# A change to a kernel

A Trainium2 kernel in raw Bass. Each change is traced through the code before it is run; then its result is given, and at the end why.

## The kernel

This version passes the check below. Parts that the changes do not touch are left out, as marked.

~~~python
from contextlib import ExitStack
import concourse.bass as bass
from concourse import mybir
F32 = mybir.dt.float32
BF16 = mybir.dt.bfloat16
I32 = mybir.dt.int32
U8 = mybir.dt.uint8
U32 = mybir.dt.uint32
ALU = mybir.AluOpType
ACT = mybir.ActivationFunctionType
AX = mybir.AxisListType.X
ds = bass.ds
P = 128
D = 128
# ... lines 15 to 17 left out
NPAD = NT * P
NLAST = N - (NT - 1) * P
TC = 7
NCH = NT // TC
CW = TC * P
GC = 14
GE = GC * P
NG = -(-E // GE)
SL = 4
# ... lines 27 to 31 left out
ACCW = NPAD + P
FAR = 1000000
KCAP = -(-(NG * NT) // P) * P
KT = KCAP // P
NOBASE = 8000000.0
EPS = 1e-5
# ... lines 38 to 54 left out
    def __init__(self, eng, sem, per_turn=0, turn=0):
        self.eng, self.sem, self.n, self.base = eng, sem, 0, turn * per_turn
    def step(self, ins):
        ins.then_inc(self.sem, 1)
        self.n += 1
        self.eng.wait_ge(self.sem, self.base + self.n)
def passed(eng, tick):
    eng.sem_inc(tick, 1)
def over(ap, n):
    return ap.unsqueeze(2).to_broadcast([ap.shape[0], ap.shape[1], n])
def rows(ap, n):
    return ap.unsqueeze(1).to_broadcast([ap.shape[0], n, ap.shape[1]])
def build(nc, x, xT, src, dst, edge_type, edge_weight, edge_attr, wpack, mats, rowpack, colpack, out):
    V = nc.vector
# ... lines 69 to 86 left out
    def sb(ctx, name, shape, dt=F32):
        return ctx.enter_context(nc.sbuf_tensor(name, shape, dt))
    def ps(ctx, name, shape):
        return ctx.enter_context(nc.psum_tensor(name, shape, F32))
    in_stage = []
    def sems(prefix, names):
        made = [nc.alloc_semaphore(name=f"{prefix}_{n}") for n in names.split()]
        in_stage.extend(made)
        return made
# ... lines 96 to 99 left out
    with ExitStack() as whole:
        tick = whole.enter_context(nc.semaphore("tick"))
        X = sb(whole, "X", [P, NPAD])
        HB = sb(whole, "HB", [P, NPAD])
        acc = sb(whole, "acc", [P, ACCW])
# ... lines 105 to 115 left out
        bias = sb(whole, "bias", [P, 11, D])
        bcol = sb(whole, "bcol", [P, 32])
        deg = sb(whole, "deg", [P, 2, NT])
        dinv = sb(whole, "dinv", [P, NT])
# ... lines 120 to 128 left out
        S = sb(whole, "S", [P, NT, 2 * H])
# ... lines 130 to 133 left out
        B_L0, B_OUT, B_GAMMA, B_BETA, B_M1, B_U1, B_U2, B_LNG, B_LNB, B_M2, B_V = range(11)
# ... lines 135 to 146 left out
        with ExitStack() as ctx:
# ... lines 148 to 158 left out
            with nc.Block() as block:
# ... lines 160 to 197 left out
                def _(dve):
# ... lines 199 to 227 left out
                    own.step(V.tensor_copy(bias[:, B_V, :], sps[:, 384:512]))
# ... lines 229 to 233 left out
                mm = pe.transpose(out_ps[:, t * P:(t + 1) * P], in_sb[:, t * P:(t + 1) * P], ident[:])
            return mm
        def times(pe, out_ps, tiles_sb, w, width=D):
# ... lines 237 to 257 stand in the diff
            ctx.callback(end_stage)
            dstF = sb(ctx, "dstF", [P, NG * GC])
            near = sb(ctx, "near", [P, NG * GC])
            mm_ = acc[:, 4 * CW + NG * GC:][:, 0:2 * P].rearrange("p (a n) -> p a n", a=2)
            gm = sb(ctx, "gm", [P, 8])
            nwI = sb(ctx, "nwI", [P, 1], I32)
            upto = acc[:, 4 * CW + NG * GC:][:, 2 * P:3 * P]
            kk = sb(ctx, "kk", [P, KCAP])
            sel = sb(ctx, "sel", [P, KCAP])
# ... lines 267 to 279 left out
            iotas, mins, turned, nwin, cums, sels, itp, table, stored, chain, lastm, lastt, tcol, trow = sems(
                "items", "iotas mins turned nwin cums sels itp table stored chain lastm lastt tcol trow")
            wr = acc[:, 4 * CW:4 * CW + NG * GC]
            hp = ps(ctx, "hp", [P, 2, 1024])
            product, taken, split = sems("h", "product taken split")
# ... lines 285 to 403 left out
        with ExitStack() as ctx:
# ... lines 405 to 425 left out
            OJ = sb(ctx, "prep_OJ", [P, 2, GC, BK], BF16)
            OJF = sb(ctx, "prep_OJF", [P, 2, GC, 5, BK], BF16)
# ... lines 428 to 433 left out
            PS = ps(ctx, "prep_PS", [P, 8, 512])
# ... lines 435 to 439 left out
            TQ = 4
# ... lines 441 to 445 left out
            product, done, chain, final, turned, dsq, rooted, tidy, hscaled, stored, listed, filled, copied, cleared, over_ready = sems(
# ... lines 447 to 449 left out
            KEY_STEPS, RANK_STEPS, ADD_STEPS = 5, 8, 2
            STEPS = KEY_STEPS + RANK_STEPS + ADD_STEPS
            with nc.Block() as block:
# ... lines 453 to 507 left out
                def _(act):
# ... lines 509 to 511 left out
                    with act.Fori(0, n) as i:
                        for s in range(SL):
# ... lines 514 to 517 left out
                            for c in range(GC):
                                for f in range(2):
                                    ins = act.activation(OJF[:, par, c, f, :], OJ[:, par, c, :], ACT.Copy,
                                                         scale=fld[:, par, f, c:c + 1])
                            ins.then_inc(scaled, 1)
                    for q in range(NTQ):
                        t0, t1 = q * TQ, min((q + 1) * TQ, NT)
# ... lines 525 to 532 left out
                def _(dve):
# ... lines 534 to 615 left out
                    def weigh_keys(k, s):
# ... lines 617 to 619 left out
                        for a in range(3):
                            ins = V.tensor_tensor(out=halves(OJF[:, par, :, 2 + a, :]), in0=halves(OJ[:, par]),
# ... lines 622 to 686 left out
                def _(pe):
# ... lines 688 to 738 left out
                    mm.then_inc(turned, 1)
                    for q in range(NTQ):
                        if q >= 2:
                            pe.wait_ge(copied, q - 1)
                        for i in range(q * TQ, min((q + 1) * TQ, NT)):
                            b, a = 3 + q % 2 * 2 + (i - q * TQ) // 2, (i - q * TQ) % 2 * 2 * P
                            for f in range(2):
                                mm = pe.matmul(PS[0:NT, b, a + f * P:a + f * P + P], RECS[:, f, i * NT:(i + 1) * NT], identb[:],
# ... lines 747 to 751 left out
        def turns(eng, to, c, body):
            t0 = eng.value_load(to[0:1, ds(c, 1)], min_val=0, max_val=KCAP // SL)
            t1 = eng.value_load(to[0:1, ds(c + 1, 1)], min_val=0, max_val=KCAP // SL)
# ... lines 755 to 760 stand in the diff
            weighted, factored = rest == "weights", rest == "factors"
            with ExitStack() as ctx:
                ctx.callback(end_stage)
                G = sb(ctx, f"{name}_G", [P, sl, GC, D])
                OH = sb(ctx, f"{name}_OH", [P, 2, GC, P])
                idx = sb(ctx, f"{name}_idx", [P, NG * GC], I32)
                rid = sb(ctx, f"{name}_rid", [P, sl, GC], I32)
                nxt = sb(ctx, f"{name}_nxt", [1, sl, 4], I32)
# ... lines 769 to 779 stand in the diff
                items_in = sems(name, "items_in0 items_in1")
                idx_in, nxt_in, picked, added, product, oh_ready, chain, rows_ready, acc_ready, done = sems(
                    name, "idx_in nxt_in picked added product oh_ready chain rows_ready acc_ready done")
                if rest:
                    dst2 = sb(ctx, f"{name}_dst2", [P, NG * GC], I32)
                    dsts_in, = sems(name, "dsts_in")
                if weighted:
                    wgt = sb(ctx, f"{name}_wgt", [P, NG * GC])
                if factored:
                    exs = sb(ctx, f"{name}_exs", [P, sl, GC * H])
                    ex_in = sems(name, " ".join(f"ex_in{s}" for s in range(sl)))
                dst_of = dst2 if rest else dstI
                if attr:
                    at_ = sb(ctx, f"{name}_at", [P, sl, GC // 2, P])
                    ep = PS[:, 0:4].rearrange("p b (h n) -> p (b h) n", h=2)[:, 0:GC // 2]
                    attr_in = sems(name, " ".join(f"attr_in{s}" for s in range(sl)))
                    ep_ready, summed = sems(name, "ep_ready summed")
                run = stage(ctx, name, PS, buf, st, acc_ready, done)
                with nc.Block() as block:
                    @block.sync
                    def _(sp):
# ... lines 801 to 808 left out
                        with sp.Fori(0, n) as i:
# ... lines 810 to 812 left out
                            for s in range(sl):
                                k = i * sl + s
                                if s % hs == 0:
                                    sp.wait_ge(added, k + hs)
# ... lines 817 to 830 left out
                        run.sync(sp)
                    @block.scalar
                    def _(act):
                        def items(i):
                            for s in range(sl):
                                for h, cs in enumerate(steps):
                                    act.wait_ge(summed, (i * sl + s) * len(steps) + h + 1)
                                    part = G[:, s, cs.start:cs.stop]
# ... lines 839 to 848 stand in the diff
                                    turns(act, to, c, items)
                                run.scalar(act, c)
                    @block.gpsimd
                    def _(pool):
                        n = pool.value_load(to[0:1, NCH:NCH + 1], min_val=1, max_val=KCAP // sl)
                        with pool.Fori(0, n) as i:
                            for s in range(sl):
                                pool.wait_ge(picked, i * sl + s + 1)
                                pool.wait_ge(added, i * sl + s + 1)
# ... lines 858 to 865 left out
                    def _(dve):
                        dve.sem_inc(added, sl)
                        V.tensor_copy(count, iota_row[:].rearrange("p (a n) -> p a n", a=2)).then_inc(chain, 1)
                        first = 1
                        if not rest:
                            V.memset(acc[:], 0.0).then_inc(chain, 1)
# ... lines 872 to 882 left out
                        def items(i):
# ... lines 884 to 918 left out
                            for s in range(sl):
# ... lines 920 to 923 left out
                                col = dve.value_load(itm[0:1, s, 1:2], min_val=0, max_val=N - 1)
                                dve.wait_ge(product, k + 1)
                                dve.wait_ge(added, k + sl)
                                V.tensor_tensor(out=acc[:, ds(col, P)], in0=acc[:, ds(col, P)], in1=wp[s % 2],
                                                op=ALU.add).then_inc(added, 1)
                                passed(dve, tick)
                                pick(s)
# ... lines 931 to 951 stand in the diff
                            def attr_product(j):
                                s, h = j // len(steps), j % len(steps)
# ... lines 954 to 961 left out
                            for s in range(sl):
                                k = i * sl + s
                                for h, cs in enumerate(steps):
# ... lines 965 to 973 left out
                                    if h == 0:
                                        pe.wait_ge(oh_ready, k + 1)
                                        if factored:
                                            pe.wait_ge(rows_ready, k + 1)
                                        pe.wait_ge(added, k + sl - 1)
# ... lines 979 to 996 stand in the diff
                ctx.callback(end_stage)
                H3 = sb(ctx, f"{name}_H3", [P, 3, NB], BF16)
                if gcn:
                    recw = sb(ctx, f"{name}_recw", [P, NTP * NT])
                    rowsb = HB[:].bitcast(BF16).rearrange("p (a n) -> p a n", a=2)
# ... lines 1002 to 1014 left out
                rows_in = sems(name, "rows_in0 rows_in1")
                ex_in = sems(name, "ex_in0 ex_in1")
                chain, scaled, stored, part, rest, hotT, hotD, got, weighed, added, taken, back = sems(
                    name, "chain scaled stored part rest hotT hotD got weighed added taken back")
                listed, = sems(name, "listed")
                with nc.Block() as block:
                    @block.sync
                    def _(sp):
                        if gcn:
                            sp.wait_ge(rest, 2 * NCH)
                        else:
                            for c in range(NCH):
                                sp.wait_ge(scaled, c + 1)
                                sp.dma_start(heads_d[c * CW:(c + 1) * CW].rearrange("(t p) f -> p t f", p=P),
                                             tiles3(HB[:, c * CW:(c + 1) * CW])).then_inc(stored, 16)
# ... lines 1030 to 1057 left out
                    def _(dve):
# ... lines 1059 to 1116 left out
                        def body(n, begun, units=W2):
                            for v in range(units):
                                hot(n, v)
                                if v:
                                    weigh(n, v - 1)
                                elif begun:
                                    weigh(n - 1, W2 - 1)
                                target_hot(n, v)
# ... lines 1125 to 1144 left out
                    def _(pe):
# ... lines 1146 to 1156 left out
                        def adds(n, v):
# ... lines 1158 to 1165 left out
                            mm.then_inc(added, 1)
                        def body(n, begun, units=W2):
                            for v in range(units):
                                fetch(n, v)
                                if v:
                                    adds(n, v - 1)
                                elif begun:
                                    adds(n - 1, W2 - 1)
# ... lines 1174 to 1183 left out
        def banks(PS, b, n=CW):
            return PS[:, b:b + 2].rearrange("p a n -> p (a n)")[:, 0:n]
        HW_ = CW // 2
        def transformer(ctx, name, l, PS, node_tile, bank=0):
            tb = sb(ctx, f"{name}_tb", [P, 2, T * D])
            pp = [PS[:, bank + 2 * s:bank + 2 * s + 2] for s in range(2)]
            tprod, = sems(name, "tprod")
            copied = sems(name, "tcopied0 tcopied1")
            stored = sems(name, "stored0 stored1")
            per = [TC - TC // 2, TC // 2]
            rows_d = trans_d[l].rearrange("(t p) f -> t p f", p=P)
            class Transformer:
                def before(self, act):
# ... lines 1197 to 1204 stand in the diff
                            mm = pe.matmul(pp[s][:, a, :], node_tile(c, t), W(W_EDGE + 8 * l + 4 * a, 4),
                                           start=True, stop=True)
                        mm.then_inc(tprod, 1)
                def tile(self, eng, c, t, copy):
                    s = t % 2
                    eng.wait_ge(tprod, c * TC + t + 1)
                    eng.wait_ge(stored[s], (c * per[s] + t // 2 + 1) * 16)
                    copy(tb[:, s, :], pp[s].rearrange("p a f -> p (a f)")).then_inc(copied[s], 1)
                def vector(self, dve, c):
                    for t in range(1, TC, 2):
                        self.tile(dve, c, t, V.tensor_copy)
                def scalar(self, act, c):
                    for t in range(TC):
                        s = t % 2
                        if s == 0:
                            self.tile(act, c, t, act.copy)
                        act.wait_ge(copied[s], c * per[s] + t // 2 + 2)
                        self.store(act, c, t)
# ... lines 1223 to 1225 left out
                def scalar_alone(self, act, c, t):
                    s = t % 2
                    self.tile(act, c, t, act.copy)
                    act.wait_ge(copied[s], c * per[s] + t // 2 + 2)
                    self.store(act, c, t)
# ... lines 1231 to 1234 left out
        def gcn_end(ctx, name, PS, buf, st, acc_ready, done):
            st_, r, sq, xT = buf
            ap_, tp, hp = banks(PS, 0), banks(PS, 2), PS[:, 2:4, 0:HW_]
            staged, turned, nchain, var_ready, rooted, normed, xturned, xcopied, hprod, hready = sems(
                name, "staged turned nchain var_ready rooted normed xturned xcopied hprod hready")
# ... lines 1240 to 1270 stand in the diff
                def turn_late(self, pe, m):
                    pe.wait_ge(normed, m + 1)
                    for t in range(TC):
                        mm = pe.transpose(tp[:, t * P:(t + 1) * P], X[:, m * CW + t * P:m * CW + (t + 1) * P], ident[:])
                    mm.then_inc(xturned, 1)
                def project(self, pe, m):
                    pe.wait_ge(xcopied, m + 1)
                    for a in range(2):
# ... lines 1279 to 1308 stand in the diff
            gp = [PS[:, 2 * k:2 * k + 2, 0:HW_] for k in range(4)]
            gprod, gates, pre, tanhed, gchain, hready = sems(name, "gprod gates pre tanhed gchain hready")
            class Gru:
                ready = hready
                def tensor(self, pe, c):
                    for a in range(2):
                        x_ = acc[:, ds(c * CW + a * HW_, HW_)]
                        h_ = HB[:, ds(c * CW + a * HW_, HW_)]
                        for k in range(2):
                            pe.matmul(gp[k][:, a, :], W(W_IH + 3 * l + k), x_, start=True, stop=False)
                            pe.matmul(gp[k][:, a, :], W(W_HH + 3 * l + k), h_, start=False, stop=True)
                        pe.matmul(gp[2][:, a, :], W(W_IH + 3 * l + 2), x_, start=True, stop=True)
                        mm = pe.matmul(gp[3][:, a, :], W(W_HH + 3 * l + 2), h_, start=True, stop=True)
                    mm.then_inc(gprod, 1)
                def scalar(self, act, c):
                    rz = C_RZ + 3 * l
                    act.wait_ge(gprod, c + 1)
                    act.activation(rg, gp[0], ACT.Sigmoid, bias=bcol[:, rz:rz + 1]).then_inc(gates, 1)
                    act.activation(zg, gp[1], ACT.Sigmoid, bias=bcol[:, rz + 1:rz + 2]).then_inc(gates, 1)
                    act.wait_ge(pre, c + 1)
                    act.activation(ng, ng, ACT.Tanh, bias=bcol[:, C_IH + 3 * l + 2:C_IH + 3 * l + 3]).then_inc(tanhed, 1)
# ... lines 1330 to 1343 left out
        def ggnn_next(ctx, name, PS, buf, st, acc_ready, done):
            hs = buf[3]
            kept, = sems(name, "kept")
            gru, table = gru_parts(name, 0, PS, buf), transformer(ctx, name, 1, PS, lambda c, t: hs[:, t * P:(t + 1) * P])
            class GgnnNext(Stage):
                before, sync = table.before, table.sync
                def scalar(self, act, c):
                    gru.scalar(act, c)
                    table.scalar(act, c)
                    act.wait_ge(kept, c + 1)
                    act.sem_inc(done, 1)
                def tensor(self, pe, c):
                    gru.tensor(pe, c)
                    pe.wait_ge(gru.ready, c + 1)
                    table.tensor(pe, c)
                def vector(self, dve, c):
                    gru.vector(dve, c)
                    dve.wait_ge(gru.ready, c + 1)
                    passed(dve, tick)
                    V.tensor_copy(HB[:, ds(c * CW, CW)], hs).then_inc(kept, 1)
                    table.vector(dve, c)
            return GgnnNext()
        def ggnn_end(ctx, name, PS, buf, st, acc_ready, done):
            r, sq, xT, hs = buf
            op_, tp, xp, sp_ = banks(PS, 0), banks(PS, 2), banks(PS, 4), PS[:, 6, 0:TC * 2 * H]
            gru = gru_parts(name, 1, PS, buf)
            oprod, nchain, var_ready, rooted, normed, xturned, xcopied, heads = sems(
                name, "oprod nchain var_ready rooted normed xturned xcopied heads")
            class GgnnEnd(Stage):
                def scalar(self, act, c):
                    gru.scalar(act, c)
                    root(act, st, var_ready, rooted, c, 1, 0)
                    act.wait_ge(xturned, c + 1)
                    act.copy(xT, tp).then_inc(xcopied, 1)
                def tensor(self, pe, c):
                    gru.tensor(pe, c)
                    pe.wait_ge(gru.ready, c + 1)
                    times(pe, op_, hs, W(W_OUT)).then_inc(oprod, 1)
                    pe.wait_ge(normed, c + 1)
                    turn_tiles(pe, tp, r).then_inc(xturned, 1)
                    pe.wait_ge(xcopied, c + 1)
                    times(pe, xp, xT, wall[:])
# ... lines 1386 to 1398 stand in the diff
                    dve.wait_ge(heads, c + 1)
                    passed(dve, tick)
                    own.step(V.tensor_copy(S[:, ds(c * TC, TC), :], sp_.rearrange("p (t s) -> p t s", t=TC)))
                    passed(dve, tick)
                    V.tensor_copy(HB[:, at], xp).then_inc(done, 1)
                    assert own.n == STEPS, own.n
            return GgnnEnd()
        def gat_end(ctx, name, PS, buf, st, acc_ready, done):
            st_, r, sq, xT = buf
# ... lines 1408 to 1431 stand in the diff
                    for t in range(TC):
                        mm = pe.transpose(tp[:, t * P:(t + 1) * P], X[:, m * CW + t * P:m * CW + (t + 1) * P], ident[:])
                    mm.then_inc(xturned, 1)
# ... lines 1435 to 1470 stand in the diff
                        sp.wait_ge(kept, c + 1)
                        sp.dma_start(msg_d[c * CW:(c + 1) * CW].rearrange("(t p) f -> p t f", p=P),
                                     tiles3(HB[:, c * CW:(c + 1) * CW])).then_inc(stored, 16)
                    sp.wait_ge(stored, 16 * NCH)
            return GatEnd()
        def mpnn_end(ctx, name, PS, buf, st, acc_ready, done):
            as_, xs, xT, u = buf
            r, sq = xs, as_
            tp, xp, mp = banks(PS, 0), banks(PS, 2), banks(PS, 4)
            staged, turned, xcopied, uprod, nchain, hidden, delta, var_ready, rooted, stored = sems(
                name, "staged turned xcopied uprod nchain hidden delta var_ready rooted stored")
            class MpnnEnd(Stage):
                def scalar(self, act, c):
                    act.wait_ge(acc_ready, c + 1)
                    act.copy(as_, acc[:, ds(c * CW, CW)])
                    act.copy(xs, X[:, ds(c * CW, CW)]).then_inc(staged, 1)
                    for k in range(2):
                        act.wait_ge(turned, c * 2 + k + 1)
                        act.copy(xT, tp).then_inc(xcopied, 1)
                    for k in range(2):
                        root(act, st, var_ready, rooted, c, 2, k)
                def tensor(self, pe, c):
                    pe.wait_ge(staged, c + 1)
                    turn_tiles(pe, tp, xs).then_inc(turned, 1)
                    times(pe, mp, as_, wcomb[:])
                    pe.wait_ge(xcopied, c * 2 + 1)
                    times(pe, xp, xT, W(W_U1X)).then_inc(uprod, 1)
                    pe.wait_ge(hidden, c + 1)
                    turn_tiles(pe, tp, u).then_inc(turned, 1)
# ... lines 1500 to 1506 stand in the diff
                    own.step(V.tensor_tensor(out=u3, in0=tiles3(mp), in1=over(cntinv[:, att], D), op=ALU.mult))
                    own.step(V.tensor_tensor(out=u, in0=u, in1=xp, op=ALU.add))
                    own.step(V.tensor_tensor(out=r3, in0=over(has[:, att], D), in1=rows(bias[:, B_V, :], TC), op=ALU.mult))
                    own.step(V.tensor_tensor(out=u, in0=u, in1=r, op=ALU.add))
                    own.step(V.tensor_tensor(out=u3, in0=u3, in1=rows(bias[:, B_U1, :], TC), op=ALU.add))
                    V.tensor_scalar(u, u, 0.0, None, ALU.max).then_inc(hidden, 1)
# ... lines 1513 to 1525 stand in the diff
                        sp.wait_ge(done, c + 1)
                        full = min((c + 1) * CW, NPAD - P)
                        sp.dma_start(out[c * CW:full].rearrange("(t p) f -> p t f", p=P),
                                     tiles3(X[:, c * CW:full])).then_inc(stored, 16)
                    sp.dma_start(out[NPAD - P:N], X[0:NLAST, NPAD - P:]).then_inc(stored, 16)
# ... lines 1531 to 1534 left out
        for l, stage in enumerate((ggnn_next, ggnn_end)):
# ... lines 1536 to 1545 left out
        with ExitStack() as ctx:
# ... lines 1547 to 1556 left out
            iotas, maxed, turned, diag, spread, tables, stored, chain, recs_in = sems(
# ... lines 1558 to 1619 left out
        def block_attention(name):
            with ExitStack() as ctx:
# ... lines 1622 to 1646 left out
                with nc.Block() as block:
# ... lines 1648 to 1661 left out
                    def _(dve):
# ... lines 1663 to 1715 left out
                        def body(n, begun, units=W2):
                            own = Chain(dve, chain)
                            own.base = n * (W2 * 2) - (2 if begun else 0)
                            for v in range(units):
                                hot(n, v)
                                if v >= 2 or begun:
                                    second_rest(*unit(n, v - 2))
                                if v >= 1 or begun:
                                    logits(*unit(n, v - 1), own)
                                    source_hot(*unit(n, v - 1))
                                    first_rest(*unit(n, v - 1))
# ... lines 1727 to 1747 left out
                    def _(act):
# ... lines 1749 to 1754 left out
                        def body(n, begun, units=W2):
# ... lines 1756 to 1780 left out
                    def _(pe):
# ... lines 1782 to 1808 left out
                        def body(n, begun, units=W2):
                            for v in range(units):
                                looks(n, v)
                                if v >= 2 or begun:
                                    adds(*unit(n, v - 2))
# ... lines 1814 to 1823 left out
        def attention(name):
            sl = FS
            with ExitStack() as ctx:
# ... lines 1827 to 1849 left out
                with nc.Block() as block:
# ... lines 1851 to 1923 left out
                    def _(dve):
# ... lines 1925 to 1930 left out
                        STEPS = sl * 5
# ... lines 1932 to 1988 left out
        with nc.If(n_rounds > 0):
            nc.all_engine_barrier()
            with ExitStack() as ctx:
                ctx.callback(end_stage)
                ends, = sems("ends", "ends")
# ... lines 1994 to 2109 left out
~~~

## The check

Each version is built for the chip and then run in the instruction-level simulator with its race detector on. The run must end, and the outputs must be finite and agree with the reference within bounds. A version can fail by a data race, a semaphore race, a deadlock, NaN or inf, wrong values, a read of memory that it has not written, or a refusal by the build. The simulator fills memory that was never written with NaN and refuses most reads of bytes that still belong to an earlier tile. The race detector takes semaphore waits and drains, with what follows from them, as order. Queue order serves between TensorE's matmuls and transposes, except in the row-tile case below; on another engine it does not order a compute instruction's write after an earlier compute instruction's read, whatever the distance. It also counts as data races, when nothing orders them, two engines on one PSUM bank and 32-partition quadrant, reads included; two matmuls from different row tiles of one tiling mode into one bank and quadrant; and two Pool instructions in which different Q7 cores both read or both write the same 16 partitions, the cores being counted from each operand's start partition. A wait on an engine's compute instruction covers its earlier compute instructions. Most reads of SBUF or PSUM bytes last written under another tensor's name are refused, padding included.

## Change 1, to the kernel above

~~~diff
--- before.py
+++ after.py
@@ -237,21 +237,33 @@
             for t in range(TC):
                 mm = pe.matmul(out_ps[:, t * width:(t + 1) * width], tiles_sb[:, t * P:(t + 1) * P], w, start=True, stop=True)
             return mm
-        def norm(dve, own, r, sq, st, var_ready, rooted, turn, n, k):
-            r3, q3 = r.rearrange("p (t f) -> p t f", f=D), sq.rearrange("p (t f) -> p t f", f=D)
-            own.step(V.tensor_reduce(st[:, 0:TC], r3, AX, ALU.add))
-            own.step(V.tensor_scalar(st[:, 0:TC], st[:, 0:TC], 1.0 / D, None, ALU.mult))
-            own.step(V.tensor_tensor(out=r3, in0=r3, in1=over(st[:, 0:TC], D), op=ALU.subtract))
-            own.step(V.tensor_tensor(out=q3, in0=r3, in1=r3, op=ALU.mult))
-            own.step(V.tensor_reduce(st[:, TC:2 * TC], q3, AX, ALU.add))
-            V.tensor_scalar(st[:, TC:2 * TC], st[:, TC:2 * TC], 1.0 / D, EPS, ALU.mult, ALU.add).then_inc(var_ready, 1)
+        def norm(dve, own, r, st, var_ready, rooted, turn, n, k, out):
+            r3, o3 = tiles3(r), tiles3(out)
+            per_tile = st[:, 2 * TC:8 * TC].rearrange("p (t s) -> p t s", s=6)
+            mean_var = st[:, 0:2 * TC].rearrange("p (t s) -> p t s", s=2)
+            if not isinstance(turn, int):
+                passed(dve, tick)
+            for t in range(TC):
+                ins = V.bn_stats(per_tile[:, t, :], r3[:, t, :])
+            own.step(ins)
+            if not isinstance(turn, int):
+                passed(dve, tick)
+            for t in range(TC):
+                ins = V.bn_aggr(mean_var[:, t, :], per_tile[:, t, :])
+            own.step(ins)
+            V.tensor_scalar(st[:, 8 * TC:9 * TC], mean_var[:, :, 1], EPS, None, ALU.add).then_inc(var_ready, 1)
             dve.wait_ge(rooted, turn * n + (k + 1))
-            own.step(V.reciprocal(st[:, TC:2 * TC], st[:, TC:2 * TC]))
-            own.step(V.tensor_tensor(out=r3, in0=r3, in1=over(st[:, TC:2 * TC], D), op=ALU.mult))
-        NORM_STEPS = 7
+            own.step(V.reciprocal(st[:, 8 * TC:9 * TC], st[:, 8 * TC:9 * TC]))
+            if not isinstance(turn, int):
+                passed(dve, tick)
+            for t in range(TC):
+                ins = V.tensor_scalar(o3[:, t, :], r3[:, t, :], mean_var[:, t, 0:1], st[:, 8 * TC + t:8 * TC + t + 1],
+                                      ALU.subtract, ALU.mult)
+            return ins
+        NORM_STEPS = 3
         def root(act, st, var_ready, rooted, turn, n, k):
             act.wait_ge(var_ready, turn * n + (k + 1))
-            act.activation(st[:, TC:2 * TC], st[:, TC:2 * TC], ACT.Sqrt).then_inc(rooted, 1)
+            act.activation(st[:, 8 * TC:9 * TC], st[:, 8 * TC:9 * TC], ACT.Sqrt).then_inc(rooted, 1)
         def tiles3(ap):
             return ap.rearrange("p (t f) -> p t f", f=D)
         with ExitStack() as ctx:
@@ -755,6 +767,13 @@
             with eng.If(t0 < t1):
                 with eng.Fori(t0, t1) as i:
                     body(i)
+        def turn_ends(eng, to):
+            return [eng.value_load(to[0:1, c:c + 1], min_val=0, max_val=KCAP // SL) for c in range(NCH + 1)]
+        def turns_between(eng, ends, c, body, free):
+            with eng.If(ends[c] < ends[c + 1]):
+                with eng.Fori(ends[c], ends[c + 1]) as i:
+                    free()
+                    body(i)
         AHEAD = 3
         def aggregate(name, table, index, stage, rest=None, attr=False, sl=SL):
             to = turns_o if rest else turns_to[:, (sl // SL - 1) * (NCH + 1):(sl // SL) * (NCH + 1)]
@@ -769,11 +788,13 @@
                 itm = sb(ctx, f"{name}_itm", [P, sl, 4], I32)
                 hs = sl // 2
                 PS = ps(ctx, f"{name}_PS", [P, 8, 512])
-                wp = [PS[:, 6, 0:P], PS[:, 4, 0:P]]
+                wp = [PS[:, 6, 0:P], PS[:, 7 if factored else 4, 0:P]]
                 count = PS[:, 1:4:2, HW_:512] if weighted else PS[:, 5:8:2, HW_:512]
+                if factored:
+                    count = PS[:, 5, 512 - P:512].rearrange("p (a n) -> p a n", a=2)
                 OHf = OH[:].rearrange("p a c n -> p (a c n)")
                 buf = [OHf[:, k * CW:(k + 1) * CW] for k in range(4)]
-                st = sb(ctx, f"{name}_st", [P, 2 * TC])
+                st = sb(ctx, f"{name}_st", [P, 9 * TC])
                 cuts = [0, GC] if rest else [0, 4, 8, 12, GC]
                 steps = [range(a, b) for a, b in zip(cuts, cuts[1:])]
                 gathered = [sems(name, " ".join(f"gathered{s}_{h}" for h in range(len(steps)))) for s in range(sl)]
@@ -839,10 +860,7 @@
                                     act.activation(part, part, ACT.Relu).then_inc(rows_ready, 1)
                         run.before(act)
                         if rest:
-                            run.scalar_front(act, 0)
-                            with act.Fori(1, NCH) as c:
-                                run.scalar(act, c)
-                            run.scalar_late(act, NCH - 1)
+                            run.scalar_all(act)
                         else:
                             with act.Fori(0, NCH) as c:
                                 if attr:
@@ -931,21 +949,21 @@
                                 if attr and s + 1 < sl:
                                     for h in range(1, len(steps)):
                                         own_part(s + 1, h)
-                        def chunk(c, end):
-                            turns(dve, to, c, items)
-                            t1 = dve.value_load(to[0:1, ds(c + 1, 1)], min_val=0, max_val=KCAP // sl)
-                            dve.wait_ge(added, t1 * sl + sl)
-                            dve.sem_inc(acc_ready, 1)
-                            end(dve, c)
-                            dve.wait_ge(done, c + 1)
                         if rest:
-                            chunk(0, run.vector_front)
-                            with dve.Fori(1, NCH) as c:
-                                chunk(c, run.vector)
-                            run.vector_late(dve, NCH - 1)
+                            ends = turn_ends(dve, to)
+                            def sums(c):
+                                turns_between(dve, ends, c, items, lambda: run.busy_with(dve, c))
+                                dve.wait_ge(added, ends[c + 1] * sl + sl)
+                                dve.sem_inc(acc_ready, 1)
+                            run.vector_all(dve, sums)
                         else:
                             with dve.Fori(0, NCH) as c:
-                                chunk(c, run.vector)
+                                turns(dve, to, c, items)
+                                t1 = dve.value_load(to[0:1, ds(c + 1, 1)], min_val=0, max_val=KCAP // sl)
+                                dve.wait_ge(added, t1 * sl + sl)
+                                dve.sem_inc(acc_ready, 1)
+                                run.vector(dve, c)
+                                dve.wait_ge(done, c + 1)
                     @block.tensor
                     def _(pe):
                         def items(i):
@@ -979,18 +997,15 @@
                                     for c in cs:
                                         mm = pe.matmul(wp[s % 2], G[:, s, c, :], OH[:, s % 2, c, :], start=c == 0, stop=c == GC - 1)
                                 mm.then_inc(product, 1)
-                        def chunk(c, end):
-                            turns(pe, to, c, items)
-                            pe.wait_ge(acc_ready, c + 1)
-                            end(pe, c)
-                            pe.wait_ge(done, c + 1)
                         if rest:
-                            for c in range(NCH):
-                                chunk(c, run.tensor if c else run.tensor_front)
-                            run.tensor_late(pe, NCH - 1)
+                            ends = turn_ends(pe, to)
+                            run.tensor_all(pe, lambda c: turns_between(pe, ends, c, items, lambda: run.busy_with(pe, c)))
                         else:
                             with pe.Fori(0, NCH) as c:
-                                chunk(c, run.tensor)
+                                turns(pe, to, c, items)
+                                pe.wait_ge(acc_ready, c + 1)
+                                run.tensor(pe, c)
+                                pe.wait_ge(done, c + 1)
         def block_pass(name, recd=None):
             gcn = name == "gcn"
             with ExitStack() as ctx:
@@ -1197,8 +1212,8 @@
                     for s in range(2):
                         act.sem_inc(copied[s], 1)
                         act.sem_inc(stored[s], 16)
-                def tensor(self, pe, c):
-                    for t in range(TC):
+                def tensor(self, pe, c, tiles=range(TC)):
+                    for t in tiles:
                         s = t % 2
                         pe.wait_ge(copied[s], c * per[s] + t // 2 + 1)
                         for a in range(2):
@@ -1240,31 +1255,28 @@
             table = transformer(ctx, name, 0, PS, lambda m, t: HB[:, m * CW + t * P:m * CW + (t + 1) * P], bank=4)
             class GcnEnd(Stage):
                 before, sync = table.before, table.sync
-                def scalar_front(self, act, c):
+                def stage(self, act, c):
                     act.wait_ge(acc_ready, c + 1)
-                    act.copy(st_, acc[:, ds(c * CW, CW)]).then_inc(staged, 1)
-                    root(act, st, var_ready, rooted, c, 1, 0)
-                    act.sem_inc(done, 1)
+                    act.copy(st_, acc[:, c * CW:(c + 1) * CW]).then_inc(staged, 1)
                 def hidden(self, act, m):
                     act.wait_ge(xturned, m + 1)
                     act.copy(xT, tp).then_inc(xcopied, 1)
                     act.wait_ge(hprod, m + 1)
-                    act.activation(HB[:, ds(m * CW, CW)].rearrange("p (a n) -> p a n", a=2), hp, ACT.Relu,
+                    act.activation(HB[:, m * CW:(m + 1) * CW].rearrange("p (a n) -> p a n", a=2), hp, ACT.Relu,
                                    bias=bcol[:, C_PROJ:C_PROJ + 1]).then_inc(hready, 1)
-                def scalar(self, act, c):
-                    m = c - 1
-                    act.wait_ge(acc_ready, c + 1)
-                    act.copy(st_, acc[:, ds(c * CW, CW)]).then_inc(staged, 1)
-                    self.hidden(act, m)
-                    for t in range(TC):
-                        table.scalar_alone(act, m, t)
-                        if t == 1:
-                            root(act, st, var_ready, rooted, c, 1, 0)
+                def scalar_all(self, act):
+                    self.stage(act, 0)
+                    root(act, st, var_ready, rooted, 0, 1, 0)
                     act.sem_inc(done, 1)
-                def scalar_late(self, act, m):
-                    self.hidden(act, m)
-                    for t in range(TC):
-                        table.scalar_alone(act, m, t)
+                    for c in range(1, NCH + 1):
+                        self.hidden(act, c - 1)
+                        if c < NCH:
+                            self.stage(act, c)
+                        for t in range(TC):
+                            table.scalar_alone(act, c - 1, t)
+                            if t == 4 and c < NCH:
+                                root(act, st, var_ready, rooted, c, 1, 0)
+                        act.sem_inc(done, 1)
                 def tensor_front(self, pe, c):
                     pe.wait_ge(staged, c + 1)
                     turn_tiles(pe, ap_, st_).then_inc(turned, 1)
@@ -1279,30 +1291,38 @@
                         mm = pe.matmul(hp[:, a, :], W(W_PROJ), xT[:, a * HW_:(a + 1) * HW_], start=True, stop=True)
                     mm.then_inc(hprod, 1)
                     pe.wait_ge(hready, m + 1)
-                    table.tensor(pe, m)
-                def tensor(self, pe, c):
-                    self.turn_late(pe, c - 1)
-                    self.tensor_front(pe, c)
-                    self.project(pe, c - 1)
-                def tensor_late(self, pe, m):
-                    self.turn_late(pe, m)
-                    self.project(pe, m)
+                def tensor_all(self, pe, items):
+                    items(0)
+                    self.tensor_front(pe, 0)
+                    for c in range(1, NCH + 1):
+                        if c < NCH:
+                            items(c)
+                        self.turn_late(pe, c - 1)
+                        self.project(pe, c - 1)
+                        if c < NCH:
+                            pe.wait_ge(acc_ready, c + 1)
+                        table.tensor(pe, c - 1, range(0, 1))
+                        if c < NCH:
+                            self.tensor_front(pe, c)
+                        table.tensor(pe, c - 1, range(1, TC))
                 def vector(self, dve, c):
                     own = Chain(dve, nchain, 4 + NORM_STEPS, c)
-                    at, r3 = ds(c * CW, CW), tiles3(r)
+                    at, r3 = slice(c * CW, (c + 1) * CW), tiles3(r)
                     dve.wait_ge(turned, c + 1)
                     own.step(V.tensor_tensor(out=r, in0=HB[:, at], in1=ap_, op=ALU.add))
-                    own.step(V.tensor_tensor(out=r3, in0=r3, in1=over(dinv[:, ds(c * TC, TC)], D), op=ALU.mult))
+                    own.step(V.tensor_tensor(out=r3, in0=r3, in1=over(dinv[:, c * TC:(c + 1) * TC], D), op=ALU.mult))
                     own.step(V.tensor_tensor(out=r3, in0=r3, in1=rows(bias[:, B_L0, :], TC), op=ALU.add))
                     own.step(V.tensor_tensor(out=r, in0=r, in1=X[:, at], op=ALU.add))
-                    norm(dve, own, r, sq, st, var_ready, rooted, c, 1, 0)
-                    passed(dve, tick)
-                    V.tensor_copy(X[:, at], r).then_inc(normed, 1)
+                    norm(dve, own, r, st, var_ready, rooted, c, 1, 0, X[:, at]).then_inc(normed, 1)
                     dve.wait_ge(normed, c + 1)
                     assert own.n == 4 + NORM_STEPS, own.n
-                vector_front = vector
-                def vector_late(self, dve, m):
-                    pass
+                def vector_all(self, dve, sums):
+                    for c in range(NCH):
+                        sums(c)
+                        self.vector(dve, c)
+                def busy_with(self, eng, c):
+                    if c:
+                        eng.wait_ge(done, c)
             return GcnEnd()
         def gru_parts(name, l, PS, buf):
             rg, zg, ng, hs = (b.rearrange("p (a n) -> p a n", a=2) for b in buf)
@@ -1386,13 +1406,13 @@
                     times(pe, sp_, xT, wa[:], width=2 * H).then_inc(heads, 1)
                 def vector(self, dve, c):
                     gru.vector(dve, c)
-                    STEPS = 2 + NORM_STEPS + 1
+                    STEPS = 4 + NORM_STEPS
                     own = Chain(dve, nchain, STEPS, c)
                     at, r3 = ds(c * CW, CW), tiles3(r)
                     dve.wait_ge(oprod, c + 1)
                     own.step(V.tensor_tensor(out=r, in0=X[:, at], in1=op_, op=ALU.add))
                     own.step(V.tensor_tensor(out=r3, in0=r3, in1=rows(bias[:, B_OUT, :], TC), op=ALU.add))
-                    norm(dve, own, r, sq, st, var_ready, rooted, c, 1, 0)
+                    own.step(norm(dve, own, r, st, var_ready, rooted, c, 1, 0, r))
                     dve.sem_inc(normed, 1)
                     passed(dve, tick)
                     V.tensor_copy(X[:, at], r)
@@ -1408,24 +1428,26 @@
             ap_, tp, hp = banks(PS, 0), banks(PS, 2), banks(PS, 4)
             staged, turned, nchain, var_ready, rooted, xturned, xcopied, mprod, kept, stored = sems(
                 name, "staged turned nchain var_ready rooted xturned xcopied mprod kept stored")
+            lifted, = sems(name, "lifted")
             class GatEnd(Stage):
                 def stage(self, act, c):
                     act.wait_ge(acc_ready, c + 1)
-                    act.copy(st_, acc[:, ds(c * CW, CW)]).then_inc(staged, 1)
-                def scalar_front(self, act, c):
-                    self.stage(act, c)
-                    for k in range(2):
-                        root(act, st, var_ready, rooted, c, 2, k)
-                def scalar_late(self, act, m):
-                    act.wait_ge(xturned, m + 1)
-                    act.copy(xT, tp).then_inc(xcopied, 1)
-                def scalar(self, act, c):
-                    self.stage(act, c)
-                    self.scalar_late(act, c - 1)
-                    for k in range(2):
-                        root(act, st, var_ready, rooted, c, 2, k)
+                    if c:
+                        act.wait_ge(turned, c)
+                    act.copy(st_, acc[:, c * CW:(c + 1) * CW]).then_inc(staged, 1)
+                def scalar_all(self, act):
+                    self.stage(act, 0)
+                    for c in range(1, NCH + 1):
+                        if c < NCH:
+                            self.stage(act, c)
+                        for k in range(2):
+                            root(act, st, var_ready, rooted, c - 1, 2, k)
+                        act.wait_ge(xturned, c)
+                        act.copy(xT, tp).then_inc(xcopied, 1)
                 def tensor_front(self, pe, c):
                     pe.wait_ge(staged, c + 1)
+                    if c:
+                        pe.wait_ge(lifted, c)
                     turn_tiles(pe, ap_, st_).then_inc(turned, 1)
                 def turn_late(self, pe, m):
                     pe.wait_ge(done, m + 1)
@@ -1435,36 +1457,46 @@
                 def messages(self, pe, m):
                     pe.wait_ge(xcopied, m + 1)
                     times(pe, hp, xT, W(W_M1X)).then_inc(mprod, 1)
-                def tensor(self, pe, c):
-                    self.turn_late(pe, c - 1)
-                    self.tensor_front(pe, c)
-                    self.messages(pe, c - 1)
-                def tensor_late(self, pe, m):
-                    self.turn_late(pe, m)
-                    self.messages(pe, m)
-                def ends(self, dve, c, late):
-                    STEPS = 4 + 2 * NORM_STEPS
+                def tensor_all(self, pe, items):
+                    items(0)
+                    self.tensor_front(pe, 0)
+                    for c in range(1, NCH + 1):
+                        if c < NCH:
+                            items(c)
+                            self.tensor_front(pe, c)
+                        self.turn_late(pe, c - 1)
+                        self.messages(pe, c - 1)
+                def ends(self, dve, c):
+                    STEPS = 3 + 2 * NORM_STEPS + 1
                     own = Chain(dve, nchain, STEPS, c)
-                    at, r3 = ds(c * CW, CW), tiles3(r)
+                    at, r3 = slice(c * CW, (c + 1) * CW), tiles3(r)
                     dve.wait_ge(turned, c + 1)
-                    own.step(V.tensor_tensor(out=r, in0=X[:, at], in1=ap_, op=ALU.add))
-                    norm(dve, own, r, sq, st, var_ready, rooted, c, 2, 0)
-                    if late:
+                    V.tensor_tensor(out=r, in0=X[:, at], in1=ap_, op=ALU.add).then_inc(lifted, 1)
+                    dve.wait_ge(lifted, c + 1)
+                    own.step(norm(dve, own, r, st, var_ready, rooted, c, 2, 0, r))
+                    if c:
                         self.vector_late(dve, c - 1)
                     own.step(V.tensor_tensor(out=r3, in0=r3, in1=rows(bias[:, B_GAMMA, :], TC), op=ALU.mult))
                     own.step(V.tensor_tensor(out=r3, in0=r3, in1=rows(bias[:, B_BETA, :], TC), op=ALU.add))
                     own.step(V.tensor_tensor(out=r, in0=r, in1=X[:, at], op=ALU.add))
-                    norm(dve, own, r, sq, st, var_ready, rooted, c, 2, 1)
-                    passed(dve, tick)
-                    V.tensor_copy(X[:, at], r).then_inc(done, 1)
+                    norm(dve, own, r, st, var_ready, rooted, c, 2, 1, X[:, at]).then_inc(done, 1)
+                    dve.wait_ge(done, c + 1)
                     assert own.n == STEPS, own.n
-                def vector_front(self, dve, c):
-                    self.ends(dve, c, False)
-                def vector(self, dve, c):
-                    self.ends(dve, c, True)
+                def vector_all(self, dve, sums):
+                    sums(0)
+                    for c in range(1, NCH + 1):
+                        if c < NCH:
+                            sums(c)
+                        self.ends(dve, c - 1)
+                    self.vector_late(dve, NCH - 1)
+                def busy_with(self, eng, c):
+                    if c:
+                        eng.wait_ge(turned, c)
+                    if c > 1:
+                        eng.wait_ge(mprod, c - 1)
                 def vector_late(self, dve, m):
                     dve.wait_ge(mprod, m + 1)
-                    V.tensor_tensor(out=tiles3(HB[:, ds(m * CW, CW)]), in0=tiles3(hp), in1=rows(bias[:, B_M1, :], TC),
+                    V.tensor_tensor(out=tiles3(HB[:, m * CW:(m + 1) * CW]), in0=tiles3(hp), in1=rows(bias[:, B_M1, :], TC),
                                     op=ALU.add).then_inc(kept, 1)
                 def sync(self, sp):
                     for c in range(NCH):
@@ -1500,7 +1532,7 @@
                     pe.wait_ge(xcopied, c * 2 + 2)
                     times(pe, xp, xT, W(W_U2)).then_inc(delta, 1)
                 def vector(self, dve, c):
-                    STEPS = 10 + 2 * NORM_STEPS
+                    STEPS = 11 + 2 * NORM_STEPS
                     own = Chain(dve, nchain, STEPS, c)
                     at, att, r3, u3 = ds(c * CW, CW), ds(c * TC, TC), tiles3(r), tiles3(u)
                     dve.wait_ge(uprod, c + 1)
@@ -1513,13 +1545,11 @@
                     dve.wait_ge(delta, c + 1)
                     own.step(V.tensor_tensor(out=r, in0=X[:, at], in1=xp, op=ALU.add))
                     own.step(V.tensor_tensor(out=r3, in0=r3, in1=rows(bias[:, B_U2, :], TC), op=ALU.add))
-                    norm(dve, own, r, sq, st, var_ready, rooted, c, 2, 0)
+                    own.step(norm(dve, own, r, st, var_ready, rooted, c, 2, 0, r))
                     own.step(V.tensor_tensor(out=r3, in0=r3, in1=rows(bias[:, B_LNG, :], TC), op=ALU.mult))
                     own.step(V.tensor_tensor(out=r3, in0=r3, in1=rows(bias[:, B_LNB, :], TC), op=ALU.add))
                     own.step(V.tensor_tensor(out=r, in0=r, in1=X[:, at], op=ALU.add))
-                    norm(dve, own, r, sq, st, var_ready, rooted, c, 2, 1)
-                    passed(dve, tick)
-                    V.tensor_copy(X[:, at], r).then_inc(done, 1)
+                    norm(dve, own, r, st, var_ready, rooted, c, 2, 1, X[:, at]).then_inc(done, 1)
                     assert own.n == STEPS, own.n
                 def sync(self, sp):
                     for c in range(NCH):
~~~

### Trace

1. Hunks in order.
 - `norm` now uses `bn_stats`/`bn_aggr`. `st` is split as 0:14 mean/var pairs, 14:56 stats, 56:63 deviation. The last operation writes `out`. `NORM_STEPS` goes 7→3, and `root` moves to 56:63.
 - `turn_ends` and `turns_between` are new; the latter calls `free()` per trip.
 - `wp[1]` moves to bank 7 for factors. `count` for factors moves to bank 5, columns 384:512. `st` becomes `[P, 63]`.
 - For `rest` kernels, the scalar, vector and tensor bodies are unrolled through `scalar_all`, `vector_all` and `tensor_all`.
 - `table.tensor` takes `tiles`.
 - GCN and GAT are re-pipelined with `busy_with`; GAT gains `lifted`.
 - GGNN and MPNN get new step counts.

2. Norm arithmetic and operands. `per_tile` is `st[:, 14:56]`, 42 = 7·6 floats, and `mean_var` is 0:14 = 7·2. Each `bn_stats` reads one 128-wide tile into 6 values, and `bn_aggr` gives mean and variance. The deviation input `mean_var[:, :, 1]` has 7 elements against 7 outputs. `ALU.subtract, ALU.mult` gives (x − mean)·rstd, and both pointer scalars are fp32 `[P,1]`, as the Trainium skill (DVE scalar operands page) requires. Every byte of `st` is written before it is read.

3. Norm ordering. The last `bn_stats` is stepped and covers the six before it, and the same holds for `bn_aggr`. The deviation goes `var_ready` → Sqrt → `rooted` → reciprocal, stepped. Does a second norm overwrite `mean_var` while the first still reads it? In GAT, GGNN and MPNN the first norm's last instruction is wrapped by `own.step(norm(...))`. The others end in `normed` or `done`, and both are awaited. In place, input and output elements coincide.

4. Step counts.
 - GCN: 4 + 3 = 7.
 - GAT: 3 + 1 + 3 + 3 = 10, against `3 + 2 * NORM_STEPS + 1` = 10.
 - GGNN: 2 + 3 + 1 + 1 = 7 = 4 + 3.
 - MPNN: the extra step is the wrapped first norm, hence 11. Its hidden lines are untouched.

 The asserts hold and the bases stay aligned.

5. PSUM layout. HW_ = 448 and CW = 896. For GAT, `ap_` is banks 0–1, `tp` 2–3, and `hp` bank 4 plus bank 5 columns 0:384. `count` at bank 5, 384:512, does not overlap `hp`. A matmul with start clears bits, not data, by the Trainium skill's PSUM page, so `count` survives. `wp` is banks 6 and 7, so a held `hp` is not overwritten by items. For GCN, `count` is banks 1 and 3 columns 448:512, `wp` is banks 6 and 4, and the table uses 4–7.

6. GAT first trips. DVE runs `sums(0)`, then `sums(1)`. ACT `stage(0)` reads acc chunk 0. Can items of chunk 1 write acc or OH over `st_` early? Each trip first waits `turned >= 1`, which follows `staged` and the transposes. If there are no items, nothing is written. ACT `stage(1)` waits `acc_ready >= 2` and `turned >= 1`. PE `tensor_front(1)` waits `staged >= 2` and `lifted >= 1`, so DVE has left `ap_` of chunk 0. `ends(0)` needs `turned >= 1` and two roots, which ACT reaches after `stage(1)`. No cycle appears.

7. GAT middle trip, c = 2. PE: `turn_late(0)` waits `done >= 1`, then `messages(0)` writes banks 4 and 5. DVE `sums(2)` reads `count` in bank 5, so does it collide? `busy_with` waits `turned >= 2` and `mprod >= 1`, so `messages(0)` has finished. The same wait frees `xT`, which lies in OH parity 1. `messages(1)` overwrites `hp` only after `xcopied >= 2` ← `xturned` ← `done >= 2`, and `done` follows `vector_late(0)` in `ends(1)`. That closes the read of `hp`. ACT's `xT` copy for chunk 1 follows `xturned >= 2`, which covers PE's earlier reads.

8. GAT last trip, c = NCH. There is no items call and no stage. ACT serves roots for NCH−1, PE gives `mprod` = NCH, and the closing `vector_late(NCH − 1)` gives `kept` = NCH for `sync`. The counts agree.

9. GCN, c = 1. ACT's `done` = 1 comes by a sequencer increment after Sqrt is issued. Is the copy of acc covered? DVE has itself awaited `turned >= 1` and `rooted >= 1` before `sums(1)`, so yes. PE runs `items(1)`, then `turn_late(0)` into banks 2–3 before any `acc_ready` wait. DVE may still be adding from banks 4 or 6, which are other banks. Its one-hot reads of `count` in bank 3 precede `oh_ready`, awaited by PE per item. The one-hot lines are left out, so a later read of `count` in a turn cannot be excluded from the page. `wait_ge(acc_ready, 2)` precedes table tile 0 in banks 4–5, where `wp[1]` lies, and precedes `tensor_front` in bank 1.

10. GCN buffers. `hidden(0)` writes `xT` after `xturned`, and PE's OH reads are over. `stage(1)` writes `st_` after `acc_ready >= 2`, with the earlier transposes covered by `xturned`. DVE and PE items of chunk 2 wait `done >= 2`. That increment follows all seven `scalar_alone` tiles, each awaited through `copied`, so banks 4–7 are free. `ap_` is rewritten by `tensor_front(1)` after `normed >= 1`, awaited in `turn_late(0)`.

11. GCN deadlock test. ACT tiles 0–4 precede `root(1)`. PE supplies tile 0, then `tensor_front(1)`, which needs `staged >= 2`, issued before the tiles. DVE `vector(1)` then reaches `var_ready` without needing tiles 5–6. DVE `sums(2)` needs `done >= 2`, which needs only `root(1)` and the tiles. It is acyclic. The split `range(0, 1)` and `range(1, TC)` keeps `tprod` at 7 per chunk.

12. Build side. `turn_ends` holds NCH + 1 register values on DVE and on PE, and N is not printed. The Trainium skill does not say how many registers there are. `st` grows by 196 bytes. Static slices replace dynamic ones, and `X[:, at]` stays dynamic only in MPNN, through `tiles3`, as other lines do with HB. The removed `passed` calls only increment `tick`; none of the printed waits uses it.

13. Weighing. No fault follows from the printed lines. The riskiest new access is the `count` read in bank 5 beside `messages`, closed by `eng.wait_ge(mprod, c - 1)`. The next is table tile 0 in bank 4, closed by `pe.wait_ge(acc_ready, c + 1)`. Remaining doubt lies in register pressure and in the unseen DVE item lines. The forecast is a pass.

Verdict before the run: it passes the check (chance of passing: 77 in 100).

### Result

The version passed the check. It also gave the right result on a Trainium2 chip.

## Why change 1 passed

A near version failed with a data race:

~~~text
RaceCondition: Single-core race (core 0)
WRITE(gcn_edges_OH) without proper synchronization with prior op READ(gcn_edges_OH) which is DVE instruction #3288, but this WRITE is only synchronized with DVE instructions through #3287.
[cut]
~~~

From that version to this one:

~~~diff
--- before.py
+++ after.py
@@ -1315,4 +1315,5 @@
                     own.step(V.tensor_tensor(out=r, in0=r, in1=X[:, at], op=ALU.add))
                     norm(dve, own, r, st, var_ready, rooted, c, 1, 0, X[:, at]).then_inc(normed, 1)
+                    dve.wait_ge(normed, c + 1)
                     assert own.n == 4 + NORM_STEPS, own.n
                 def vector_all(self, dve, sums):
@@ -1480,4 +1481,5 @@
                     own.step(V.tensor_tensor(out=r, in0=r, in1=X[:, at], op=ALU.add))
                     norm(dve, own, r, st, var_ready, rooted, c, 2, 1, X[:, at]).then_inc(done, 1)
+                    dve.wait_ge(done, c + 1)
                     assert own.n == STEPS, own.n
                 def vector_all(self, dve, sums):
~~~

The easiest place to break is the reuse of `OH` by the GCN stage. `r` is a slice of `OHf`, so the seven closing `V.tensor_scalar` calls in `norm` read `gcn_edges_OH` while writing `X[:, at]`. `vector_all` then goes straight to `sums(c + 1)`, whose items likely rewrite the one-hots on DVE (those lines are left out).

`busy_with` does not cover those reads. `done` comes from ACT: for chunk 0 it follows `root`, so `done >= 1` shows the square root was issued but says nothing of the normalizing reads. `done >= 2` likewise follows `root` for chunk 1 and rests on `normed` only through chunk 0.

The line that orders them is `dve.wait_ge(normed, c + 1)`, since the increment sits on the last of the seven and a wait covers earlier ones.

Without it the near version raced: a WRITE of `gcn_edges_OH` against READ #3288, synchronized only through #3287. Likely #3287 is the reciprocal, awaited by `own.step`, and #3288 the first closing `tensor_scalar`; the message does not name them.

The deciding rule comes from the check's text: queue order off TensorE does not order a write after an earlier read.

The trace in hindsight. The forecast was right. Step 3 decided it with "both are awaited", but never named the read of `r` in `OH` against the next chunk's one-hots; step 10 covered `xT`, `st_`, `ap_` and banks 4–7, not `r`. False steps:
- Step 2, "both pointer scalars are fp32 ... requires": the page asks only that the two share a dtype.
- Step 7, "GAT middle trip, c = 2. PE: `turn_late(0)`": trip 2 runs `turn_late(1)`; 0 belongs to trip 1.
- Step 12, "stays dynamic only in MPNN": GGNN also has `at` as `ds(c * CW, CW)` and uses `X[:, at]`.

Step 9 rested on left-out one-hot lines. The pass settles the register doubt of step 12 and, for the check, the `count` doubt of step 9.

To carry over. When a norm's copy-out is fused away so that its last instructions read a scratch slice shared with the next chunk's buffers, check that a wait or an explicit drain on the same engine covers those very reads before it rewrites the buffer; a semaphore raised after an earlier step does not cover them.
